# Moving the final gated residual merge of both stages from GpSimd to VectorE, with the matching semaphore waits

A Trainium2 kernel in raw Bass, reviewed for correctness before it was run.

## The reference

~~~python
import numpy as np
import jax
import jax.numpy as jnp
def _softmax(x, axis=-1):
    return jax.nn.softmax(x, axis=axis)
def _gelu(x):
    return jax.nn.gelu(x, approximate=True)
def _silu(x):
    return jax.nn.silu(x)
def _sigmoid(x):
    return jax.nn.sigmoid(x)
def _layernorm(x, axis=-1, eps=1e-05):
    m = jnp.mean(x, axis=axis, keepdims=True)
    v = jnp.var(x, axis=axis, keepdims=True)
    return (x - m) / jnp.sqrt(v + eps)
def _scatter_add(tgt, idx, src, axis=0):
    return tgt.at[idx].add(src)
def _segment_sum(src, seg, n):
    return jax.ops.segment_sum(src, seg, n)
kernel_name = 'mk_recurrent_d2_jaxref_r8_f5b4fe'
def setup_inputs(seed: int=0):
    np.random.seed(seed)
    _w = jnp.asarray
    def _L0_attn_setup():
        import jax, jax.numpy as jnp
        import numpy as np
        import math
        H = 16
        DN = 128
        DR = 64
        DV = 128
        ROPE_BASE = 10000.0
        def _rope_cos_sin(seq_len, dim, dtype):
            inv_freq = 1.0 / ROPE_BASE ** (jnp.arange(0, dim, 2, dtype=jnp.float32) / dim)
            t = jnp.arange(seq_len, dtype=jnp.float32)
            freqs = t[:, None] * inv_freq[None, :]
            return (jnp.cos(freqs).astype(dtype), jnp.sin(freqs).astype(dtype))
        def _apply_rope(x, cos, sin):
            half = x.shape[-1] // 2
            x1, x2 = (x[..., :half], x[..., half:])
            c = cos[None, :, None, :]
            s = sin[None, :, None, :]
            return jnp.concatenate([x1 * c - x2 * s, x1 * s + x2 * c], axis=-1)
        key = jax.random.key(seed)
        ks = jax.random.split(key, 5)
        hidden = 256
        B, S = (1, 256)
        q_size = H * (DN + DR)
        v_size = H * DV
        std = 0.02
        return {'hidden_states': jax.random.normal(ks[0], (B, S, hidden), jnp.float32), 'Wq': jax.random.normal(ks[1], (q_size, hidden), jnp.float32) * std, 'Wk': jax.random.normal(ks[2], (q_size, hidden), jnp.float32) * std, 'Wv': jax.random.normal(ks[3], (v_size, hidden), jnp.float32) * std, 'Wo': jax.random.normal(ks[4], (hidden, v_size), jnp.float32) * std}
    _L0_attn_in = _L0_attn_setup()
    def _L0_ffn_setup():
        import jax, jax.numpy as jnp
        import numpy as np
        DIM = 256
        HID = 704
        ZERO_POINT = 128.0
        def _qlinear(x, wq, scale):
            W = (wq.astype(jnp.float32) - ZERO_POINT) * scale[:, None]
            return jnp.einsum('bsd,hd->bsh', x, W)
        key = jax.random.key(seed)
        ks = jax.random.split(key, 7)
        B, S = (4, 256)
        sg = jax.random.uniform(ks[1], (HID,)) * (0.02 / np.sqrt(DIM)) + 0.0001
        su = jax.random.uniform(ks[3], (HID,)) * (0.02 / np.sqrt(DIM)) + 0.0001
        sd = jax.random.uniform(ks[5], (DIM,)) * (0.02 / np.sqrt(HID)) + 0.0001
        return {'x': jax.random.normal(ks[0], (B, S, DIM), dtype=jnp.float32), 'wq_gate': jax.random.randint(ks[2], (HID, DIM), 0, 32, dtype=jnp.int32), 's_gate': sg, 'wq_up': jax.random.randint(ks[4], (HID, DIM), 0, 32, dtype=jnp.int32), 's_up': su, 'wq_down': jax.random.randint(ks[6], (DIM, HID), 0, 32, dtype=jnp.int32), 's_down': sd}
    _L0_ffn_in = _L0_ffn_setup()
    def _L1_attn_setup():
        import jax, jax.numpy as jnp
        import numpy as np
        EPS = 1e-06
        def rmsnorm(t, w):
            var = jnp.mean(t * t, axis=-1, keepdims=True)
            return t * jax.lax.rsqrt(var + EPS) * w
        key = jax.random.key(seed)
        ks = jax.random.split(key, 6)
        B, L, dim, H = (2, 256, 256, 16)
        D = dim // H
        x = jax.random.normal(ks[0], (B, L, dim), dtype=jnp.float32)
        w_qkv = jax.random.normal(ks[1], (3 * dim, dim), dtype=jnp.float32) * dim ** (-0.5)
        q_norm_w = jnp.ones((D,), dtype=jnp.float32)
        k_norm_w = jnp.ones((D,), dtype=jnp.float32)
        w_proj = jax.random.normal(ks[2], (dim, dim), dtype=jnp.float32) * dim ** (-0.5)
        b_proj = jnp.zeros((dim,), dtype=jnp.float32)
        return {'x': x, 'w_qkv': w_qkv, 'q_norm_w': q_norm_w, 'k_norm_w': k_norm_w, 'w_proj': w_proj, 'b_proj': b_proj}
    _L1_attn_in = _L1_attn_setup()
    def _L1_ffn_setup():
        import jax, jax.numpy as jnp
        import numpy as np
        B, S, H, I, E, TOP_K, NS = (2, 256, 256, 176, 8, 2, 2)
        SI = I * NS
        INIT = 0.02
        key = jax.random.key(seed)
        ks = jax.random.split(key, 9)
        f32 = jnp.float32
        return {'hidden_states': jax.random.normal(ks[0], (B, S, H), f32), 'router_w': jax.random.normal(ks[1], (E, H), f32) * INIT, 'gate_w': jax.random.normal(ks[2], (E, H, I), f32) * INIT, 'up_w': jax.random.normal(ks[3], (E, H, I), f32) * INIT, 'down_w': jax.random.normal(ks[4], (E, I, H), f32) * INIT, 's_gate_w': jax.random.normal(ks[5], (H, SI), f32) * INIT, 's_gate_b': jnp.zeros((SI,), f32), 's_up_w': jax.random.normal(ks[6], (H, SI), f32) * INIT, 's_up_b': jnp.zeros((SI,), f32), 's_down_w': jax.random.normal(ks[7], (SI, H), f32) * INIT, 's_down_b': jnp.zeros((H,), f32)}
    _L1_ffn_in = _L1_ffn_setup()
    _d = {'L0_attn_hidden_states': _L0_attn_in['hidden_states'], 'L0_attn_Wq': _L0_attn_in['Wq'], 'L0_attn_Wk': _L0_attn_in['Wk'], 'L0_attn_Wv': _L0_attn_in['Wv'], 'L0_attn_Wo': _L0_attn_in['Wo'], 'L0_ffn_wq_gate': _L0_ffn_in['wq_gate'], 'L0_ffn_s_gate': _L0_ffn_in['s_gate'], 'L0_ffn_wq_up': _L0_ffn_in['wq_up'], 'L0_ffn_s_up': _L0_ffn_in['s_up'], 'L0_ffn_wq_down': _L0_ffn_in['wq_down'], 'L0_ffn_s_down': _L0_ffn_in['s_down'], 'L1_attn_w_qkv': _L1_attn_in['w_qkv'], 'L1_attn_q_norm_w': _L1_attn_in['q_norm_w'], 'L1_attn_k_norm_w': _L1_attn_in['k_norm_w'], 'L1_attn_w_proj': _L1_attn_in['w_proj'], 'L1_attn_b_proj': _L1_attn_in['b_proj'], 'L1_ffn_router_w': _L1_ffn_in['router_w'], 'L1_ffn_gate_w': _L1_ffn_in['gate_w'], 'L1_ffn_up_w': _L1_ffn_in['up_w'], 'L1_ffn_down_w': _L1_ffn_in['down_w'], 'L1_ffn_s_gate_w': _L1_ffn_in['s_gate_w'], 'L1_ffn_s_gate_b': _L1_ffn_in['s_gate_b'], 'L1_ffn_s_up_w': _L1_ffn_in['s_up_w'], 'L1_ffn_s_up_b': _L1_ffn_in['s_up_b'], 'L1_ffn_s_down_w': _L1_ffn_in['s_down_w'], 'L1_ffn_s_down_b': _L1_ffn_in['s_down_b']}
    _x0 = _d['L0_attn_hidden_states']
    _d['L0_attn_hidden_states'] = jax.random.normal(jax.random.fold_in(jax.random.key(seed), 1), (8, 256, 256), dtype=_x0.dtype)
    del _x0
    return _d
def reference(L0_attn_hidden_states, L0_attn_Wq, L0_attn_Wk, L0_attn_Wv, L0_attn_Wo, L0_ffn_wq_gate, L0_ffn_s_gate, L0_ffn_wq_up, L0_ffn_s_up, L0_ffn_wq_down, L0_ffn_s_down, L1_attn_w_qkv, L1_attn_q_norm_w, L1_attn_k_norm_w, L1_attn_w_proj, L1_attn_b_proj, L1_ffn_router_w, L1_ffn_gate_w, L1_ffn_up_w, L1_ffn_down_w, L1_ffn_s_gate_w, L1_ffn_s_gate_b, L1_ffn_s_up_w, L1_ffn_s_up_b, L1_ffn_s_down_w, L1_ffn_s_down_b):
    def _L0_attn_ref(hidden_states, Wq, Wk, Wv, Wo):
        import jax, jax.numpy as jnp
        import numpy as np
        import math
        H = 16
        DN = 128
        DR = 64
        DV = 128
        ROPE_BASE = 10000.0
        def _rope_cos_sin(seq_len, dim, dtype):
            inv_freq = 1.0 / ROPE_BASE ** (jnp.arange(0, dim, 2, dtype=jnp.float32) / dim)
            t = jnp.arange(seq_len, dtype=jnp.float32)
            freqs = t[:, None] * inv_freq[None, :]
            return (jnp.cos(freqs).astype(dtype), jnp.sin(freqs).astype(dtype))
        def _apply_rope(x, cos, sin):
            half = x.shape[-1] // 2
            x1, x2 = (x[..., :half], x[..., half:])
            c = cos[None, :, None, :]
            s = sin[None, :, None, :]
            return jnp.concatenate([x1 * c - x2 * s, x1 * s + x2 * c], axis=-1)
        B, S, _ = hidden_states.shape
        q = hidden_states @ Wq.T
        k = hidden_states @ Wk.T
        v = hidden_states @ Wv.T
        q_nope = q[:, :, :H * DN].reshape(B, S, H, DN)
        q_rope = q[:, :, H * DN:].reshape(B, S, H, DR)
        k_nope = k[:, :, :H * DN].reshape(B, S, H, DN)
        k_rope = k[:, :, H * DN:].reshape(B, S, H, DR)
        v = v.reshape(B, S, H, DV)
        cos, sin = _rope_cos_sin(S, DR, hidden_states.dtype)
        q_rope = _apply_rope(q_rope, cos, sin)
        k_rope = _apply_rope(k_rope, cos, sin)
        scores = jnp.einsum('bqhd,bkhd->bhqk', q_nope, k_nope) / math.sqrt(DN) + jnp.einsum('bqhd,bkhd->bhqk', q_rope, k_rope) / math.sqrt(DR)
        attn = jax.nn.softmax(scores, axis=-1)
        out = jnp.einsum('bhqk,bkhd->bqhd', attn, v)
        out = out.reshape(B, S, H * DV)
        return out @ Wo.T
    def _L0_ffn_ref(x, wq_gate, s_gate, wq_up, s_up, wq_down, s_down):
        import jax, jax.numpy as jnp
        import numpy as np
        DIM = 256
        HID = 704
        ZERO_POINT = 128.0
        def _qlinear(x, wq, scale):
            W = (wq.astype(jnp.float32) - ZERO_POINT) * scale[:, None]
            return jnp.einsum('bsd,hd->bsh', x, W)
        gate = _qlinear(x, wq_gate, s_gate)
        gate = jax.nn.silu(gate)
        up = _qlinear(x, wq_up, s_up)
        return _qlinear(gate * up, wq_down, s_down)
    def _L1_attn_ref(x, w_qkv, q_norm_w, k_norm_w, w_proj, b_proj):
        import jax, jax.numpy as jnp
        import numpy as np
        EPS = 1e-06
        def rmsnorm(t, w):
            var = jnp.mean(t * t, axis=-1, keepdims=True)
            return t * jax.lax.rsqrt(var + EPS) * w
        B, L, dim = x.shape
        H = 16
        D = dim // H
        qkv = jnp.einsum('bld,ed->ble', x, w_qkv)
        qkv = qkv.reshape(B, L, 3, H, D).transpose(2, 0, 3, 1, 4)
        q, k, v = (qkv[0], qkv[1], qkv[2])
        q = rmsnorm(q, q_norm_w)
        k = rmsnorm(k, k_norm_w)
        scale = D ** (-0.5)
        scores = jnp.einsum('bhqd,bhkd->bhqk', q, k) * scale
        attn = jax.nn.softmax(scores, axis=-1)
        out = jnp.einsum('bhqk,bhkd->bhqd', attn, v)
        out = out.transpose(0, 2, 1, 3).reshape(B, L, dim)
        return jnp.einsum('bld,ed->ble', out, w_proj) + b_proj
    def _L1_ffn_ref(hidden_states, router_w, gate_w, up_w, down_w, s_gate_w, s_gate_b, s_up_w, s_up_b, s_down_w, s_down_b):
        import jax, jax.numpy as jnp
        import numpy as np
        B, S, H, I, E, TOP_K, NS = (2, 256, 256, 176, 8, 2, 2)
        SI = I * NS
        INIT = 0.02
        b, s, h = hidden_states.shape
        x = hidden_states.reshape(-1, h)
        T = x.shape[0]
        num_experts = router_w.shape[0]
        logits = x @ router_w.T
        probs = jax.nn.softmax(logits.astype(jnp.float32), axis=-1)
        topk_w, topk_idx = jax.lax.top_k(probs, TOP_K)
        topk_w = topk_w / jnp.sum(topk_w, axis=-1, keepdims=True)
        combine = jnp.zeros((T, num_experts), probs.dtype)
        combine = combine.at[jnp.arange(T)[:, None], topk_idx].add(topk_w)
        def expert_step(acc, ws):
            gw, uw, dw, ce = ws
            out = jax.nn.silu(x @ gw) * (x @ uw) @ dw
            return (acc + ce[:, None].astype(out.dtype) * out, None)
        moe_out, _ = jax.lax.scan(expert_step, jnp.zeros_like(x), (gate_w, up_w, down_w, combine.T))
        shared = jax.nn.silu(x @ s_gate_w + s_gate_b) * (x @ s_up_w + s_up_b) @ s_down_w + s_down_b
        return (moe_out + shared).reshape(b, s, h)
    x = L0_attn_hidden_states
    xn = _layernorm(x, axis=-1)
    s = _L0_attn_ref(xn, L0_attn_Wq, L0_attn_Wk, L0_attn_Wv, L0_attn_Wo)
    g = _silu(_L0_ffn_ref(xn, L0_ffn_wq_gate, L0_ffn_s_gate, L0_ffn_wq_up, L0_ffn_s_up, L0_ffn_wq_down, L0_ffn_s_down))
    x = x + s * g
    xn = _layernorm(x, axis=-1)
    s = _L1_attn_ref(xn, L1_attn_w_qkv, L1_attn_q_norm_w, L1_attn_k_norm_w, L1_attn_w_proj, L1_attn_b_proj)
    g = _silu(_L1_ffn_ref(xn, L1_ffn_router_w, L1_ffn_gate_w, L1_ffn_up_w, L1_ffn_down_w, L1_ffn_s_gate_w, L1_ffn_s_gate_b, L1_ffn_s_up_w, L1_ffn_s_up_b, L1_ffn_s_down_w, L1_ffn_s_down_b))
    x = x + s * g
    return x
_drawn_inputs = setup_inputs
def setup_inputs(seed=0):
    import zlib
    import numpy as np
    out = dict(_drawn_inputs(seed))
    spreads = {'L1_attn_q_norm_w': (1.0, 0.6),
     'L1_attn_k_norm_w': (1.0, 0.6),
     'L1_attn_b_proj': (0.0, 0.8),
     'L1_ffn_s_gate_b': (0.0, 0.8),
     'L1_ffn_s_up_b': (0.0, 0.8),
     'L1_ffn_s_down_b': (0.0, 0.8)}
    factors = {'L0_attn_Wq': 8.0,
     'L0_attn_Wk': 8.0,
     'L0_attn_Wv': 8.0,
     'L0_attn_Wo': 8.0,
     'L0_ffn_s_gate': 8.0,
     'L0_ffn_s_up': 8.0,
     'L0_ffn_s_down': 8.0,
     'L1_attn_w_qkv': 8.0,
     'L1_attn_w_proj': 8.0,
     'L1_ffn_router_w': 8.0,
     'L1_ffn_gate_w': 8.0,
     'L1_ffn_up_w': 8.0,
     'L1_ffn_down_w': 8.0,
     'L1_ffn_s_gate_w': 8.0,
     'L1_ffn_s_up_w': 8.0,
     'L1_ffn_s_down_w': 8.0}
    for name, (base, spread) in spreads.items():
        noise = np.random.default_rng([zlib.crc32(name.encode()), seed]).standard_normal(out[name].shape)
        drawn = base * np.exp(spread * noise) if base else spread * noise
        out[name] = jnp.asarray(drawn.astype(out[name].dtype))
    for name, factor in factors.items():
        out[name] = (out[name] * factor).astype(out[name].dtype)
    return out
~~~

## The kernel before

This version passed the check below.

Parts that the change does not touch are left out, as marked.

~~~python
from contextlib import ExitStack
import math
import concourse.bass as bass
from concourse import mybir
F32 = mybir.dt.float32
F32R = mybir.dt.float32r
I32 = mybir.dt.int32
ALU = mybir.AluOpType
ACT = mybir.ActivationFunctionType
AX = mybir.AxisListType
P = 128
D = 256
KC = D // P
NTOK, SEQ, BATCH = 2048, 256, 8
NT = NTOK // P
STEP = 512
NSTEP = NTOK // STEP
TT = STEP // P
H, DN, DR, DV = 16, 128, 64, 128
HG = 4
NG = H // HG
HALF = DR // 2
HID = 704
HT = 6
HREST = HID - (HT - 1) * P
H1, D1 = 16, 16
E, I1 = 8, 176
SI = 2 * I1
MW = E * I1 + SI
MT = 14
ME = E * I1 // P
MREST = MW - (MT - 1) * P
LN_EPS, RMS_EPS = 1e-5, 1e-6
SCALE0 = 1.0 / math.sqrt(DN)
SCALE1 = D1 ** -0.5
NSH = MT - ME
TB = SEQ // P
VG, VSTRIDE, VBLK = 4, 160, 640
ROOT_BITS = float(0x5F3759DF - (1 << 22))
NPIECE = MT + KC + 2
NCHUNK, CHUNK = 10, 512
C_RK, C_RQ, C_V, C_QK, C_O = 0, 1, 2, 4, 8
W_R, W_V, W_QK, W_O, W_END = 0, 1024, 2048, 4096, 5120
NST = NG * NSTEP
# ... lines 45 to 49 left out
class Names:
    def __init__(self, nc, ctx, prefix):
        self.nc, self.ctx, self.prefix = nc, ctx, prefix
    def sb(self, name, shape, dt=F32):
        return self.ctx.enter_context(self.nc.sbuf_tensor(self.prefix + name, shape, dt))
    def ps(self, name, shape=(P, 512)):
        return self.ctx.enter_context(self.nc.psum_tensor(self.prefix + name, list(shape), F32))
    def sem(self, name):
        return self.ctx.enter_context(self.nc.semaphore(self.prefix + name))
# ... lines 59 to 103 left out
def stage_first(nc, a, sh, s0, xn_dram, g_dram, wgu_dram, wd_dram, w1_dram, wp_dram):
    wg_in, wu_in, wd_in, scale_in, scale_rest_in, sd_in = (a[k] for k in ("wg", "wu", "wd", "scale", "scale_rest", "sd"))
    STEPS = (2, 3, 0, 1)
    L = HT * NSTEP
    NHID, NRAW, NSPLIT = 3, 4, 3
    PIECES = [("g", i) for i in range(2)] + [("m", i) for i in range(MT)] + [("w", i) for i in range(KC)] + [("p", i) for i in range(2)]
    PIECES = [("g", 0), ("g", 1)] + [x for i in range(8) for x in (("m", i), ("g", i + 2))] + [("m", i) for i in range(8, MT)] \
        + [("w", i) for i in range(KC)] + [("p", i) for i in range(2)]
    PIECE_AT = {}
    for i in range(len(PIECES)):
        PIECE_AT.setdefault(min(3 + i * 20 // len(PIECES), L - 2), []).append(i)
    OUT = {i: j for j, i in enumerate(i for i, x in enumerate(PIECES) if x[0] != "g")}
    OUT_COUNT = {i: sum(32 if PIECES[k][0] == "m" else 16 for k in OUT if k <= i and OUT[k] % NSPLIT == OUT[i] % NSPLIT) for i in OUT}
    AT_OUT = {j: i for i, j in OUT.items()}
    with ExitStack() as ctx:
# ... lines 119 to 133 left out
        T = [n.ps(f"turn{i}") for i in range(KC)]
        G = [n.ps(f"gate{i}") for i in range(2)]
        U = [n.ps(f"up{i}") for i in range(2)]
        Y = [n.ps(f"down{i}") for i in range(2)]
        S = {s: n.sem(s) for s in ("id_in", "own", "consts", "ve_ready", "rs_ready", "xn_ready", "turned", "xs_hi", "xs_lo",
# ... lines 139 to 453 left out
def stage_attention0(nc, a, sh, s0, l1, xn_dram, g_dram, w1_dram, wp_dram, wgu_dram):
    UN = 2 * HG
    N = NST * UN
    NJ = 4
    NRAW = 4
    KDMA, QDMA = 16 * 6, 16 * 4
    FIRST = ["k1", "q2", "k2", "q3", "k3", "q0", "k0", "q1"]
# ... lines 461 to 475 left out
    SLOTS = [(st, u) for st in range(-1, NST + 1) for u in range(UN if st < NST else 3)]
    ORDER = [job for slot in SLOTS for part in slot_jobs(*slot) for job in part]
    JOB = {job: i for i, job in enumerate(ORDER)}
    SPLIT = {job: i for i, job in enumerate(job for job in ORDER if job[0][0] in "qkv")}
    CHUNK_SLOT = []
# ... lines 481 to 483 left out
    CHUNK_AT = {slot: i for i, slot in enumerate(CHUNK_SLOT)}
# ... lines 485 to 494 left out
    LAST = NST - NSTEP
    NCH = NCHUNK * (NG - 1)
    def extra(d, i, g):
        return NCH + 4 * (d - LAST) + 2 * i + g
    def merges(job):
        return job[0][0] == "o" and job[1] >= LAST
    MERGES = {(d, i): 2 * (d - LAST) + i for d in range(LAST, NST) for i in range(2)}
    NEEDS = {"rk0": C_RK, "rq0": C_RQ, "v0": C_V + 1, "q0": C_QK, "k0": C_QK + 1, "q2": C_QK + 2, "k2": C_QK + 3, "o0": C_O + 1}
    with ExitStack() as ctx:
# ... lines 504 to 517 left out
        PJ = [n_.ps(f"job{i}") for i in range(NJ)]
        PS = [n_.ps(f"score{i}") for i in range(2)]
        PT = n_.ps("turn")
        PO = n_.ps("out")
# ... lines 522 to 524 left out
        S = {s: n_.sem(s) for s in (
# ... lines 526 to 539 left out
        with nc.Block() as block:
            @block.sync
            def _(sp):
# ... lines 543 to 545 left out
                def load_chunk(i):
                    if i >= NRAW:
                        sp.wait_ge(S["w_lo"], i - NRAW + 1)
                    sp.dma_start(raw[:, i % NRAW, :], weights[i // NCHUNK + 1, i % NCHUNK]).then_inc(raw_in[i % NRAW], 16)
                def load_chunks(first, count):
                    for i in range(max(first, 0), min(first + count, len(CHUNK_SLOT))):
# ... lines 552 to 571 left out
                def load_rest(d, i):
                    if extra(d, i, 0) - NRAW < NCH:
                        sp.wait_ge(S["w_lo"], extra(d, i, 1) - NRAW + 1)
                    else:
                        sp.wait_ge(S["merged"], MERGES[d, i] - 1)
                    t = (d - LAST) * TT + 2 * i
                    at = extra(d, i, 0) % NRAW
                    sp.dma_start(raw[:, at, :].rearrange("p (t d) -> p t d", t=2),
                                 a["x"][t * P:(t + 2) * P, :].rearrange("(t p) d -> p t d", p=P)).then_inc(raw_in[at], 16)
                    at += 1
                    sp.dma_start(raw[:, at, :], g_dram[d - LAST, :, i]).then_inc(raw_in[at], 16)
                load_chunks(0, NRAW)
                for st in range(-1, NST - 1):
# ... lines 585 to 595 left out
                    if 0 <= st and st + 2 < NST:
                        sp.wait_ge(S["job_full"], JOB[("k3", st)] + 1)
                        load_x(st + 2)
                    stack_q(d, 0)
# ... lines 600 to 607 left out
                    if d % NSTEP == 1 and d > NSTEP:
                        load_chunks(base + 2, 2)
                    if d > LAST:
                        for i in range(2):
                            load_rest(d - 1, i)
                for i in range(2):
                    load_rest(NST - 1, i)
                sp.wait_ge(S["job_full"], JOB["k1", NST - 1] + 1)
                for c in range(KC):
                    sp.dma_start(l1.w[:, :, c].bitcast(F32), w1_dram[c]).then_inc(l1.w_in, 16)
                for i in range(2):
                    sp.dma_start(l1.wp[:, :, 2 * i:2 * i + 2].bitcast(F32).rearrange("p s a d -> p s (a d)"), wp_dram[i]).then_inc(l1.w_in, 16)
                sp.wait_ge(S["job_full"], JOB["k3", NST - 1] + 1)
                for K in range(2):
                    sp.dma_start(l1.wgu[:, K].bitcast(F32), wgu_dram[K]).then_inc(l1.gu_in[K], 16)
                sp.wait_ge(S["merged"], 2 * NSTEP)
            @block.gpsimd
            def _(pool):
                def rotate(d, q, i):
                    r = rot[q]
                    pool.wait_ge(S["job_free"], JOB[(f"r{q}1", d)] + 1)
                    pool.tensor_tensor(r[:, 0, :], r[:, 0, :], r[:, 2, :], ALU.subtract).then_inc(S["rot_add"], 1)
                    pool.tensor_tensor(r[:, 1, :], r[:, 1, :], r[:, 3, :], ALU.add).then_inc(S["rot_add"], 1)
                def rotate_lo(d, q, i):
                    r = rot[q]
                    pool.wait_ge(S["rot_hi"], 2 * d + i + 1)
                    pool.tensor_tensor(r[:, 0:2, :].bitcast(F32R), r[:, 0:2, :], r[:, 2:4, :],
                                       ALU.subtract).then_inc(S["rot_lo"], 1)
                def normalise(n):
                    pool.wait_ge(S["sum_inv"], n + 1)
                    e = pr[:, n % 2]
                    pool.tensor_tensor(e, e, ri[:, n % 2, :].unsqueeze(2).broadcast_to([P, 2, SEQ]), ALU.mult)\
                        .then_inc(S["norm_ready"], 1)
                def merge(d, i):
                    acc = sacc[:, (d - LAST) * TT + 2 * i:(d - LAST) * TT + 2 * i + 2, :]
                    k, at = MERGES[d, i], extra(d, i, 0) % NRAW
                    xg = [raw[:, at + j, :].rearrange("p (t d) -> p t d", t=2) for j in range(2)]
                    for j in range(2):
                        pool.wait_ge(raw_in[at + j], 16 * (extra(d, i, j) // NRAW + 1))
                    pool.wait_ge(S["job_free"], JOB[f"o{i}", d] + 1)
                    pool.tensor_tensor(acc, acc, xg[1], ALU.mult).then_inc(S["gated"], 1)
                    pool.wait_ge(S["gated"], k + 1)
                    pool.tensor_tensor(acc, acc, xg[0], ALU.add).then_inc(S["merged"], 1)
                def pow_x(m):
                    pool.wait_ge(l1.ve_ready, m + 1)
# ... lines 653 to 655 left out
                for st, u in SLOTS:
                    n, q = UN * st + u, rotated(st, u) if st >= 0 else None
                    if q:
                        rotate(st + 1, q, "kq".index(q))
                    if 0 <= n + 1 < N:
                        normalise(n + 1)
                    if q:
                        rotate_lo(st + 1, q, "kq".index(q))
                    if (st, u) in CHUNK_AT:
                        i = CHUNK_AT[st, u]
                        at = slice(CHUNK * (i % NCHUNK), CHUNK * (i % NCHUNK + 1))
                        pool.wait_ge(S["w_hi"], i + 1)
                        pool.tensor_tensor(wl[:, at], raw[:, i % NRAW, :], wh[:, at], ALU.subtract).then_inc(S["w_lo"], 1)
                    if (st, u) in ((NST - 2, 3), (NST - 1, 3)):
                        pow_x(st - (NST - 2))
                    for job in slot_jobs(st, u)[1]:
                        if merges(job):
                            merge(job[1], int(job[0][1]))
            @block.scalar
            def _(act):
                def job_hi(job):
                    name, _ = job
                    if name[0] in "qkv":
                        act.wait_ge(S["job_full"], JOB[job] + 1)
                        act.activation(target(job)[0], PJ[JOB[job] % NJ][:, :], ACT.Copy,
                                       scale=SCALE0 if name[0] == "q" else 1.0).then_inc(S["job_hi"], 1)
                def rot_hi(d, q, i):
                    act.wait_ge(S["rot_add"], 4 * d + 2 * i + 2)
                    act.activation(rot[q][:, 2:4, :].bitcast(F32R), rot[q][:, 0:2, :], ACT.Copy).then_inc(S["rot_hi"], 1)
                def exps(n):
                    act.wait_ge(S["max_ready"], n + 1)
                    if n >= 2:
# ... lines 688 to 700 left out
                for st, u in SLOTS:
# ... lines 702 to 716 left out
                    if (st, u) in CHUNK_AT:
                        i = CHUNK_AT[st, u]
                        act.wait_ge(raw_in[i % NRAW], 16 * (i // NRAW + 1))
                        act.wait_ge(S["job_full"], chunk_free(i))
                        act.activation(wh[:, CHUNK * (i % NCHUNK):CHUNK * (i % NCHUNK + 1)], raw[:, i % NRAW, :], ACT.Copy)\
                           .then_inc(S["w_hi"], 1)
            @block.vector
            def _(dve):
                dve.memset(sk[DR:P, 1, :, :].bitcast(F32), 0.0).then_inc(S["zeroed"], 1)
                def job_out(job):
                    name, d = job
                    bank, i = PJ[JOB[job] % NJ], int(name[-1])
                    if name[0] == "r":
                        q = name[1]
                        half = int(name[2])
                        if half == 0 and d >= 1:
                            for j in range(HG):
                                dve.wait_ge((kstack_in if q == "k" else qstack_in)[j], (KDMA if q == "k" else QDMA) * d)
                        dve.wait_ge(S["job_full"], JOB[job] + 1)
                        for s in range(2):
                            m = dve.tensor_tensor(rot[q][:, 2 * half + s, :].rearrange("p (b n) -> p b n", b=2),
                                                  bank[:, :].rearrange("p (b n) -> p b n", b=2),
                                                  tab[:, 2 * "qk".index(q) + (s if half == 0 else 1 - s), :].unsqueeze(1)
                                                  .broadcast_to([P, 2, SEQ]), ALU.mult)
                        m.then_inc(S["job_free"], 1)
                    elif name[0] == "o":
                        dve.wait_ge(S["job_full"], JOB[job] + 1)
                        at = (d % NSTEP) * TT + 2 * i
                        acc = sacc[:, at:at + 2, :]
# ... lines 746 to 748 left out
                        else:
                            m = dve.tensor_tensor(acc, acc, part, ALU.add)
                        m.then_inc(S["job_free"], 1)
                    else:
                        hi, lo = target(job)
                        dve.wait_ge(S["job_hi"], SPLIT[job] + 1)
                        if name[0] == "q":
                            dve.scalar_tensor_tensor(out=lo, in0=bank[:, :], scalar=SCALE0, in1=hi, op0=ALU.mult, op1=ALU.subtract)\
                               .then_inc(S["job_free"], 1)
                        else:
                            dve.tensor_tensor(lo, bank[:, :], hi, ALU.subtract).then_inc(S["job_free"], 1)
                steps = [0]
                def own(i):
# ... lines 762 to 764 left out
                def stats_x(m):
                    dve.wait_ge(S["merged"], m + 1)
                    if m >= 1:
                        dve.wait_ge(l1.rs_ready, m)
                    stats_rows(dve, own, l1, sacc[:, m * TB:(m + 1) * TB, :]).then_inc(l1.ve_ready, 1)
                def norm_x(m):
                    dve.wait_ge(l1.rs_ready, m + 1)
                    root_rows(dve, own, l1)
                    norm_rows(dve, l1, sacc[:, m * TB:(m + 1) * TB, :]).then_inc(l1.xn_ready, 1)
                def rotate(d, q, i):
                    r = rot[q]
                    dve.wait_ge(S["job_free"], JOB[(f"r{q}1", d)] + 1)
                    dve.tensor_tensor(r[:, 0, :], r[:, 0, :], r[:, 2, :], ALU.subtract).then_inc(S["rot_add"], 1)
                    dve.tensor_tensor(r[:, 1, :], r[:, 1, :], r[:, 3, :], ALU.add).then_inc(S["rot_add"], 1)
                def rotate_lo(d, q, i):
                    r = rot[q]
# ... lines 781 to 797 left out
                        dve.tensor_tensor(ot[:, 1, h % HG, :], PO[:, :], ot[:, 0, h % HG, :], ALU.subtract).then_inc(S["out_free"], 1)
                    if 0 <= n + 1 < N:
                        dve.wait_ge(S["exp_ready"], n + 2)
                        dve.reciprocal(ri[:, (n + 1) % 2, :], sm[:, (n + 1) % 2, :]).then_inc(S["sum_inv"], 1)
                    for job in first:
                        job_out(job)
                    if 0 <= n < N:
                        dve.wait_ge(S["turn_hi"], n + 1)
                        dve.tensor_tensor(pt[:, n % 2, 1, :], PT[:, :], pt[:, n % 2, 0, :], ALU.subtract).then_inc(S["turn_free"], 1)
                    if (st, u) in ((NST - 2, 1), (NST - 1, 1)):
                        stats_x(st - (NST - 2))
                    if (st, u) == (NST - 2, 5):
                        norm_x(0)
                    for job in second:
                        job_out(job)
            @block.tensor
            def _(pe):
                def do_job(job):
                    name, d = job
                    at = JOB[job]
                    if at >= NJ:
                        pe.wait_ge(S["job_free"], at - NJ + 1)
                    if name in NEEDS and d % NSTEP == 0 and d >= NSTEP:
                        pe.wait_ge(S["w_lo"], chunk_count(d // NSTEP, NEEDS[name]))
                    bank = PJ[at % NJ]
                    if name[0] == "o":
                        i = int(name[1])
                        pe.wait_ge(S["out_free"], (d + 1) * HG)
                        for t in range(2):
                            a = (2 * i + t) * P
                            for h in range(HG):
# ... lines 829 to 845 left out
                def scores(n):
# ... lines 847 to 851 left out
                    if bb == 0:
                        pe.wait_ge(S["job_free"], max(JOB[f"q{h}", d], JOB[f"k{h}", d]) + 1)
                        pe.wait_ge(kstack_in[h], KDMA * (d + 1))
                        pe.wait_ge(qstack_in[h], QDMA * (d + 1))
# ... lines 856 to 872 left out
                def values(n):
                    d, h, bb = n // UN, n % UN // 2, n % 2
                    pe.wait_ge(S["turn_free"], n + 1)
                    if bb == 0:
                        if n >= 2:
                            pe.wait_ge(S["out_free"], n // 2)
                        pe.wait_ge(S["job_free"], JOB["v3", d] + 1)
                    for kc in range(2):
                        vv = [v[:, d % 2, s, 2 * bb + kc, h * DV:(h + 1) * DV] for s in range(2)]
# ... lines 882 to 897 left out
def stage_layer1(nc, sh, l1, wgu_dram, wd_dram, ct_dram, out):
    N = BATCH * H1
    L = MT * NSTEP
    NJ, NPS, NSTK, NGU, ND, NCB, NHID = 3, 1, 3, 3, 3, 3, 3
    SLOTS = range(-H1, N + 5)
    T, Q, V, S_, P_, LOG, CMB, GU, DH = 4, 12, 12, 4, 12, 20, 4, 12, 6
    COST = {"T": T, "Q0": Q, "Q1": Q, "V": V, "P0": P_, "P1": P_, "L": LOG, "C": CMB, "G": GU, "U": GU, "D0": DH, "D1": DH}
    UNIT, SLOT_GOAL, EARLY_GOAL = 10, 30.6, 14
# ... lines 906 to 923 left out
    PIECES = [x for K in range(L + 2) for x in (("G", K), ("U", K), ("D0", K - 2), ("D1", K - 2)) if x[1] >= 0 and not (K >= L and x[1] == K)]
# ... lines 925 to 932 left out
    AT = {item: n for n in SLOTS for item in ITEMS[n]}
    ORDER = [("T", 0)] + [item for n in SLOTS for item in ITEMS[n] if item[0][0] != "D"]
    JOB = {item: i for i, item in enumerate(ORDER)}
    U_AT = {n: [K for K in range(L) if AT["U", K] == n] for n in SLOTS}
    HID_AT = {n: [K for K in range(L) if AT["U", K] + 1 == n] for n in SLOTS}
    SUM_AT = {AT["D1", MT * (s + 1) - 1] + 1: s for s in range(NSTEP)}
    MERGE_AT = {max(n + 2, 2 * H1 * (s + 1) + 6) + 2 * i: (s, i) for n, s in SUM_AT.items() for i in range(4)}
# ... lines 940 to 959 left out
    with ExitStack() as ctx:
# ... lines 961 to 981 left out
        y, yt = n_.sb("y", [P, 2, 2 * D]), n_.sb("yt", [P, 2, 2 * D])
        PJ = [n_.ps(f"job{i}") for i in range(NJ)]
        PS = [n_.ps(f"score{i}") for i in range(NPS)]
        PT = n_.ps("turn")
        PO = n_.ps("out")
        Y = [n_.ps(f"down{i}") for i in range(2)]
        job_free = [n_.sem(f"job_free{i}") for i in range(NJ)]
        gu_in = l1.gu_in
        d_in, cb_in = ([n_.sem(f"{s}_in{i}") for i in range(3)] for s in ("d", "cb"))
        ct_stored = [n_.sem(f"ct_stored{i}") for i in range(2)]
        S = {s: n_.sem(s) for s in (
            "own", "consts", "zeroed", "vp_zeroed", "job_full", "xs_hi", "v_hi", "spread",
            "sq_ready", "ms_ready", "newton", "scaled", "weighted", "k_hi", "q_hi", "k_lo", "q_lo",
            "score_full", "max_ready", "exp_ready", "sum_inv", "norm_ready", "turn_full", "turn_hi", "turn_free",
            "pv_done", "out_hi", "out_free", "tanh_ready", "gate_done", "cmul", "hid_hi", "hid_lo", "down_done",
            "lg_exp", "cm_ready", "y_ready", "y_tanh", "y_act", "gated", "merged", "stored")}
        def wait_free(engine, item):
            i = JOB[item]
            engine.wait_ge(job_free[i % NJ], i // NJ + 1)
        def wait_full(engine, item):
            engine.wait_ge(S["job_full"], JOB[item] + 1)
        def bank_of(item):
            return PJ[JOB[item] % NJ] if item in JOB else None
        def free_of(item):
            return job_free[JOB[item] % NJ]
        def tokens(m, t):
            at = (m % 2) * SEQ + t * P
            return slice(at, at + P)
        def heads(t, part, half):
            at = part * D + half * P
            return qk[:, t, at:at + P].rearrange("p (h d) -> p h d", d=D1).unsqueeze(2).broadcast_to([P, 8, 2, D1])
        def half_of(rows, t, half):
            return rows[:, t, 8 * half:8 * half + 8]
        def wait_merged(engine, s):
            engine.wait_ge(S["merged"], 2 * s + 2)
        with nc.Block() as block:
            @block.sync
            def _(sp):
                def load_gu(K):
                    if K >= NGU:
                        sp.wait_ge(S["job_full"], JOB["U", K - NGU] + 1)
                    sp.dma_start(wgu[:, K % NGU].bitcast(F32), wgu_dram[K % MT]).then_inc(gu_in[K % NGU], 16)
                def load_d(K):
# ... lines 1025 to 1028 left out
                    wait_free(sp, ("C", s))
                    if s >= 2:
                        sp.wait_ge(S["cmul"], ME * (s - 1))
                    sp.dma_start(ct_dram[s % 2], ct[:, :]).then_inc(ct_stored[s % 2], 16)
                    sp.wait_ge(ct_stored[s % 2], 16 * (s // 2 + 1))
                def load_cb(K):
                    s, k = step_of(K)
                    j = routed_before(K)
                    if j >= NCB:
                        sp.wait_ge(S["cmul"], j - NCB + 1)
                    for e, lo, hi in experts(k - NSH):
                        sp.dma_start(cb[lo:hi, j % NCB, :], ct_dram[s % 2, e:e + 1, :].broadcast_to([hi - lo, STEP]))\
                          .then_inc(cb_in[j % NCB], 16)
                def store(s):
                    for i in range(2):
                        sp.wait_ge(S["merged"], 2 * s + i + 1)
                        sp.dma_start(out[s, i * 2 * P:(i + 1) * 2 * P].rearrange("(t p) d -> p t d", p=P),
                                     x1[:, s * TT + 2 * i:s * TT + 2 * i + 2, :]).then_inc(S["stored"], 16)
                for K in range(L + 1):
                    if 2 <= K < L:
                        load_gu(K)
                    if K >= 1:
                        load_d(K - 1)
                    s, k = step_of(K)
                    if k == NSH + 1 and s < NSTEP:
                        store_combine(s)
                    if K >= 1 and not is_shared(K - 1):
                        load_cb(K - 1)
                    if K >= 26 and (K - 26) % MT == 0:
                        store((K - 26) // MT)
                store(NSTEP - 1)
                sp.wait_ge(S["stored"], 32 * NSTEP)
            @block.gpsimd
            def _(pool):
# ... lines 1063 to 1108 left out
                def hid_lo(K):
                    pool.wait_ge(S["hid_hi"], K + 1)
                    pool.tensor_tensor(hid[:, K % NHID, 1, :], ga[:, K % 2, :], hid[:, K % NHID, 0, :], ALU.subtract).then_inc(S["hid_lo"], 1)
                def gate_out(s, i):
                    yy = y[:, i, :].rearrange("p (t d) -> p t d", t=2)
                    pool.wait_ge(S["y_act"], 2 * s + i + 1)
                    wait_free(pool, ("P1", 2 * s + i))
                    pool.tensor_tensor(yy, yy, s1[:, s % 2, 2 * i:2 * i + 2, :], ALU.mult).then_inc(S["gated"], 1)
                def merge(s, i):
                    at = slice(s * TT + 2 * i, s * TT + 2 * i + 2)
                    yy = y[:, i, :].rearrange("p (t d) -> p t d", t=2)
                    pool.wait_ge(S["gated"], 2 * s + i + 1)
                    pool.tensor_tensor(x1[:, at, :], x1[:, at, :], yy, ALU.add).then_inc(S["merged"], 1)
                pool.memset(three_halves[:, :], 1.5).then_inc(S["consts"], 1)
                pool.wait_ge(S["consts"], 1)
# ... lines 1124 to 1134 left out
                            spread(b + 1, (u - 6 + 1) // 5)
                    if u == 2 and 0 <= b < BATCH:
                        spread(b, 3)
                    if u == 15 and 0 <= b + 1 and b + 3 < BATCH:
                        pow_x(b + 3)
                    if n in MERGE_AT and MERGE_AT[n][0] < NSTEP - 1:
                        s, i = MERGE_AT[n]
                        (merge if i % 2 else gate_out)(s, i // 2)
                    if 0 <= n + 1 < N:
                        normalise(n + 1)
                    for K in HID_AT[n]:
                        hid_lo(K)
                    for K in U_AT[n]:
                        if not is_shared(K):
                            combine(K)
                for i in range(2):
                    gate_out(NSTEP - 1, i)
                    merge(NSTEP - 1, i)
            @block.scalar
            def _(act):
                def job_out(item):
                    name, m = item
                    bank = bank_of(item)
                    if name == "T":
                        wait_full(act, item)
                        act.activation(xs[:, m // 2 % 2, 0, :, (m % 2) * SEQ:(m % 2 + 1) * SEQ],
                                       bank[:, :].rearrange("p (c n) -> p c n", c=KC), ACT.Copy).then_inc(S["xs_hi"], 1)
                    elif name == "V":
                        wait_full(act, item)
                        if m >= 1:
                            act.wait_ge(S["spread"], VG * m)
                        act.activation(vc[:, 0].rearrange("p t h d -> p (t h d)"), bank[:, :], ACT.Copy).then_inc(S["v_hi"], 1)
                    elif name[0] == "Q":
# ... lines 1168 to 1228 left out
                def out_hi(g):
                    act.wait_ge(S["pv_done"], 4 * g + 4)
                    if g >= VG:
                        wait_full(act, ("P1", g // VG - 1))
                    act.activation(ot[:, 0, g % VG, :], PO[:, 0:SEQ], ACT.Copy).then_inc(S["out_hi"], 1)
                def hid_hi(K):
# ... lines 1235 to 1240 left out
                    act.activation(hid[:, K % NHID, 0, :], ga[:, K % 2, :], ACT.Copy).then_inc(S["hid_hi"], 1)
                def y_tanh(s):
                    for i in range(2):
                        act.wait_ge(S["y_ready"], 2 * s + i + 1)
                        act.activation(yt[:, i, :], y[:, i, :], ACT.Tanh, scale=0.5).then_inc(S["y_tanh"], 1)
                job_out(("T", 0))
                for n in SLOTS:
# ... lines 1248 to 1257 left out
                    if r == 1 and 0 <= s < NSTEP:
                        wait_free(act, ("L", s))
                        act.activation(lg[:, :, :], lg[:, :, :], ACT.Exp).then_inc(S["lg_exp"], 1)
                    if n >= 6 and (n - 6) % 4 == 0 and (n - 6) // 4 < VG * BATCH:
                        out_hi((n - 6) // 4)
# ... lines 1263 to 1273 left out
            def _(dve):
# ... lines 1275 to 1279 left out
                def stats_x(m):
                    dve.wait_ge(l1.rs_ready, m)
                    stats_rows(dve, own, l1, x1[:, m * TB:(m + 1) * TB, :]).then_inc(l1.ve_ready, 1)
                def norm_x(m):
                    dve.wait_ge(l1.rs_ready, m + 1)
# ... lines 1285 to 1287 left out
                def job_out(item):
# ... lines 1289 to 1319 left out
                    elif name == "G":
                        if is_shared(m):
# ... lines 1322 to 1324 left out
                            dve.scalar_tensor_tensor(out=ga[:, m % 2, :], in0=gt[:, m % 2, :], scalar=1.0, in1=gz[:, :],
                                                     op0=ALU.add, op1=ALU.mult).then_inc(S["gate_done"], 1)
                        else:
                            dve.wait_ge(S["tanh_ready"], routed_before(m) + 1)
                            if m >= 2:
                                dve.wait_ge(S["hid_lo"], m - 1)
                            dve.scalar_tensor_tensor(out=ga[:, m % 2, :], in0=gt[:, m % 2, :], scalar=1.0, in1=bank[:, :],
                                                     op0=ALU.add, op1=ALU.mult).then_inc(free_of(item), 1)
                    elif name == "U":
                        wait_full(dve, item)
                        if is_shared(m):
                            dve.wait_ge(S["gate_done"], shared_before(m) + 1)
                            dve.scalar_tensor_tensor(out=ga[:, m % 2, :], in0=bank[:, :], scalar=sh.bias[:, m % MT, 1:2],
                                                     in1=ga[:, m % 2, :], op0=ALU.add, op1=ALU.mult).then_inc(free_of(item), 1)
                        else:
                            wait_free(dve, ("G", m))
# ... lines 1341 to 1362 left out
                def routing(s, part):
                    if part == 0:
                        dve.wait_ge(S["lg_exp"], s + 1)
                        own(dve.tensor_reduce(m1[:, :], lg[:, :, :], AX.X, ALU.max))
                        own(dve.tensor_tensor(eq[:, :, :], lg[:, :, :], rows(m1[:, :]), ALU.is_equal))
# ... lines 1368 to 1379 left out
                    else:
# ... lines 1381 to 1383 left out
                        if s >= 1:
                            wait_full(dve, ("C", s - 1))
                        dve.tensor_tensor(oh[:, :, :], oh2[:, :, :], rows(m1[:, :]), ALU.mult).then_inc(S["cm_ready"], 1)
                def out_lo(g):
                    dve.wait_ge(S["out_hi"], g + 1)
                    dve.tensor_tensor(ot[:, 1, g % VG, :], PO[:, 0:SEQ], ot[:, 0, g % VG, :], ALU.subtract).then_inc(S["out_free"], 1)
                def y_sum(s):
                    for i in range(2):
                        dve.wait_ge(S["down_done"], 2 * (MT * (s + 1) - 1) + i + 1)
                        if s >= 1:
                            dve.wait_ge(S["merged"], 2 * (s - 1) + i + 1)
                        dve.tensor_tensor(y[:, i, :].rearrange("p (t d) -> p t d", t=2), Y[i][:, :].rearrange("p (t d) -> p t d", t=2),
                                          sh.db[:, :].unsqueeze(1).broadcast_to([P, 2, D]), ALU.add).then_inc(S["y_ready"], 1)
                def y_act(s):
                    for i in range(2):
                        dve.wait_ge(S["y_tanh"], 2 * s + i + 1)
                        dve.scalar_tensor_tensor(out=y[:, i, :], in0=yt[:, i, :], scalar=1.0, in1=y[:, i, :],
                                                 op0=ALU.add, op1=ALU.mult).then_inc(S["y_act"], 1)
                job_out(("T", 0))
                norm_x(1)
# ... lines 1404 to 1429 left out
                            scale_rows(b + 1)
                        if u in (8, 12):
                            k_lo(b + 1, (u - 8) // 4)
                    s, r = divmod(n + 12, 2 * H1)
                    if r in (1, 2, 3) and 0 <= s < NSTEP:
                        routing(s, r - 1)
                    for item in first:
                        job_out(item)
                    if 0 <= n + 1 < N:
                        dve.wait_ge(S["exp_ready"], n + 2)
                        dve.reciprocal(ri[:, (n + 1) % 3, :], sm[:, (n + 1) % 3, :]).then_inc(S["sum_inv"], 1)
                    for item in second:
                        job_out(item)
                if SLOTS[-1] in SUM_AT:
                    y_act(SUM_AT[SLOTS[-1]])
            @block.tensor
            def _(pe):
                def do_item(item):
                    name, m = item
                    if name[0] == "D":
                        half = int(name[1])
                        s, k = step_of(m)
                        pe.wait_ge(S["hid_lo"], m + 1)
                        pe.wait_ge(d_in[m % ND], 16 * (m // ND + 1))
                        if k == 0 and s >= 1:
                            pe.wait_ge(S["y_ready"], 2 * (s - 1) + half + 1)
                        wh, wl = (wd[:, m % ND, q, :] for q in range(2))
                        for tt in (2 * half, 2 * half + 1):
                            o = Y[half][:, (tt % 2) * D:(tt % 2 + 1) * D]
                            hh, hl = (hid[:, m % NHID, q, tt * P:(tt + 1) * P] for q in range(2))
                            pe.matmul(o, hh, wh, start=(k == 0 and tt % 2 == 0), stop=False, skip_group_check=True)
# ... lines 1461 to 1465 left out
                    if at >= NJ:
                        pe.wait_ge(job_free[at % NJ], at // NJ)
                    bank = PJ[at % NJ]
                    if name == "T":
# ... lines 1470 to 1505 left out
                    elif name == "C":
                        pe.wait_ge(S["cm_ready"], m + 1)
                        for t in range(TT):
                            i = pe.transpose(bank[0:E, t * P:(t + 1) * P], oh[:, t, :], ident[:, :])
# ... lines 1510 to 1571 left out
def program(nc, a, out):
    xn0 = nc.dram_tensor("xn0_scratch", [NSTEP, P, 2, KC, STEP], F32, kind="Internal").ap()
    g0 = nc.dram_tensor("g0_scratch", [NSTEP, P, 2, 2 * D], F32, kind="Internal").ap()
    w1 = nc.dram_tensor("w1_scratch", [KC, P, 2, 3 * D], F32, kind="Internal").ap()
    wp = nc.dram_tensor("wp_scratch", [2, P, 2, 2 * D], F32, kind="Internal").ap()
    wgu = nc.dram_tensor("wgu_scratch", [MT, P, 2, 2 * D], F32, kind="Internal").ap()
    wd = nc.dram_tensor("wd_scratch", [MT, P, 2, D], F32, kind="Internal").ap()
    ct = nc.dram_tensor("ct_scratch", [2, E, STEP], F32, kind="Internal").ap()
# ... lines 1580 to 1599 left out
def rope_tables():
# ... lines 1601 to 1603 left out
    cos, sin = (np.tile(f(angle.astype(np.float64)), (HG, 1)) for f in (np.cos, np.sin))
# ... lines 1605 to 1626 left out
def kernel(**inputs):
# ... lines 1628 to 1634 left out
    data = {
# ... lines 1636 to 1643 left out
        "norm_w": _np.concatenate([_np.tile(i["L1_attn_q_norm_w"], H1), _np.tile(i["L1_attn_k_norm_w"], H1)])[None],
# ... lines 1645 to 1656 left out
    for name, value in data.items():
        arrays["in_" + name] = _np.ascontiguousarray(value)
        args[name] = nc.dram_tensor("in_" + name, value.shape, _mybir.dt.from_np(value.dtype), kind="ExternalInput").ap()
    out = nc.dram_tensor("out_x", (NSTEP, STEP, D), F32, kind="ExternalOutput").ap()
# ... lines 1661 to 1664 left out
~~~

## The change

At the end of the first attention stage and at the end of the second layer, the last two token tiles are gated and added to the residual after all other work has drained. The change takes this last pair of elementwise operations from GpSimd and gives it to VectorE, which is faster on two-input operations and is the engine that has just produced the operands. GpSimd keeps the other seven merges of each stage. The SyncEngine waits are lowered or redirected, and a new semaphore `last_merged` releases the final store.

~~~diff
--- before.py
+++ after.py
@@ -619,9 +619,9 @@
                     sp.dma_start(l1.wp[:, :, 2 * i:2 * i + 2].bitcast(F32).rearrange("p s a d -> p s (a d)"), wp_dram[i]).then_inc(l1.w_in, 16)
                 sp.wait_ge(S["job_full"], JOB["k3", NST - 1] + 1)
                 for K in range(2):
                     sp.dma_start(l1.wgu[:, K].bitcast(F32), wgu_dram[K]).then_inc(l1.gu_in[K], 16)
-                sp.wait_ge(S["merged"], 2 * NSTEP)
+                sp.wait_ge(S["merged"], 2 * NSTEP - 1)
             @block.gpsimd
             def _(pool):
                 def rotate(d, q, i):
                     r = rot[q]
@@ -668,9 +668,9 @@
                         pool.tensor_tensor(wl[:, at], raw[:, i % NRAW, :], wh[:, at], ALU.subtract).then_inc(S["w_lo"], 1)
                     if (st, u) in ((NST - 2, 3), (NST - 1, 3)):
                         pow_x(st - (NST - 2))
                     for job in slot_jobs(st, u)[1]:
-                        if merges(job):
+                        if merges(job) and job != ("o1", NST - 1):
                             merge(job[1], int(job[0][1]))
             @block.scalar
             def _(act):
                 def job_hi(job):
@@ -809,8 +809,16 @@
                     if (st, u) == (NST - 2, 5):
                         norm_x(0)
                     for job in second:
                         job_out(job)
+                last = NSTEP * TT - 2
+                at = extra(NST - 1, 1, 0) % NRAW
+                xg = [raw[:, at + j, :].rearrange("p (t d) -> p t d", t=2) for j in range(2)]
+                for j in range(2):
+                    dve.wait_ge(raw_in[at + j], 16 * (extra(NST - 1, 1, j) // NRAW + 1))
+                dve.wait_ge(S["job_free"], JOB["o1", NST - 1] + 1)
+                own(dve.tensor_tensor(sacc[:, last:, :], sacc[:, last:, :], xg[1], ALU.mult))
+                own(dve.tensor_tensor(sacc[:, last:, :], sacc[:, last:, :], xg[0], ALU.add))
             @block.tensor
             def _(pe):
                 def do_job(job):
                     name, d = job
@@ -993,9 +1001,9 @@
             "own", "consts", "zeroed", "vp_zeroed", "job_full", "xs_hi", "v_hi", "spread",
             "sq_ready", "ms_ready", "newton", "scaled", "weighted", "k_hi", "q_hi", "k_lo", "q_lo",
             "score_full", "max_ready", "exp_ready", "sum_inv", "norm_ready", "turn_full", "turn_hi", "turn_free",
             "pv_done", "out_hi", "out_free", "tanh_ready", "gate_done", "cmul", "hid_hi", "hid_lo", "down_done",
-            "lg_exp", "cm_ready", "y_ready", "y_tanh", "y_act", "gated", "merged", "stored")}
+            "lg_exp", "cm_ready", "y_ready", "y_tanh", "y_act", "gated", "merged", "last_merged", "stored")}
         def wait_free(engine, item):
             i = JOB[item]
             engine.wait_ge(job_free[i % NJ], i // NJ + 1)
         def wait_full(engine, item):
@@ -1040,9 +1048,12 @@
                         sp.dma_start(cb[lo:hi, j % NCB, :], ct_dram[s % 2, e:e + 1, :].broadcast_to([hi - lo, STEP]))\
                           .then_inc(cb_in[j % NCB], 16)
                 def store(s):
                     for i in range(2):
-                        sp.wait_ge(S["merged"], 2 * s + i + 1)
+                        if (s, i) == (NSTEP - 1, 1):
+                            sp.wait_ge(S["last_merged"], 1)
+                        else:
+                            sp.wait_ge(S["merged"], 2 * s + i + 1)
                         sp.dma_start(out[s, i * 2 * P:(i + 1) * 2 * P].rearrange("(t p) d -> p t d", p=P),
                                      x1[:, s * TT + 2 * i:s * TT + 2 * i + 2, :]).then_inc(S["stored"], 16)
                 for K in range(L + 1):
                     if 2 <= K < L:
@@ -1146,11 +1157,10 @@
                         hid_lo(K)
                     for K in U_AT[n]:
                         if not is_shared(K):
                             combine(K)
-                for i in range(2):
-                    gate_out(NSTEP - 1, i)
-                    merge(NSTEP - 1, i)
+                gate_out(NSTEP - 1, 0)
+                merge(NSTEP - 1, 0)
             @block.scalar
             def _(act):
                 def job_out(item):
                     name, m = item
@@ -1441,8 +1451,14 @@
                     for item in second:
                         job_out(item)
                 if SLOTS[-1] in SUM_AT:
                     y_act(SUM_AT[SLOTS[-1]])
+                last = NT - 2
+                yy = y[:, 1, :].rearrange("p (t d) -> p t d", t=2)
+                dve.wait_ge(S["y_act"], 2 * NSTEP)
+                wait_free(dve, ("P1", BATCH - 1))
+                own(dve.tensor_tensor(yy, yy, s1[:, (NSTEP - 1) % 2, 2:4, :], ALU.mult))
+                dve.tensor_tensor(x1[:, last:, :], x1[:, last:, :], yy, ALU.add).then_inc(S["last_merged"], 1)
             @block.tensor
             def _(pe):
                 def do_item(item):
                     name, m = item
~~~

## The check

The check is the build for the chip, then a run in the instruction-level simulator with its race detector on. The run must end, and the outputs must be finite and agree with the reference within bounds. The ways it can end:

A. it passes
B. a data race: two accesses to the same memory (SBUF, PSUM or DRAM) that nothing orders, a PSUM bank conflict among them
C. a semaphore race: a wait that different increments can meet, or an increment or clear that is not ordered with a wait and can change what the wait sees
D. deadlock or hang: instructions wait on each other for ever, whether the build finds the cycle, the simulator stops, or the run times out
E. NaN or inf turns up in an output or on the way
F. wrong values: finite, but they differ from the reference by more than the check allows
G. a read of memory that was never written or still holds another tile's data, or an access out of bounds
H. the build refuses the kernel: no space, an operand or instruction that the hardware rules do not allow, or a check of the builder such as low-precision accumulation
I. the chip stops the program with an error

## The review, before the run

**Attention stage, the merge itself.** The skipped job is `("o1", NST - 1)`, with MERGES index 2·3+1 = 7.
- GpSimd addressed rows 3·4+2 = 14 to 16. The new code uses `last = NSTEP * TT - 2` = 14 and an open slice, which is the same range in a 16-row `sacc`.
- The order is preserved: multiply by `xg[1]` (g), then add `xg[0]` (x).

**Raw buffers.** `extra(NST - 1, 1, 0)` = 30+12+2 = 44, so `at` = 0 and the tiles are raw 0 and 1.
- The wait is 16·(44//4+1) = 192.
- Ring slot 0 receives chunks 0, 4, …, 28 (eight loads) and extras 32, 36, 40 and 44 (four loads). That makes twelve loads, so 192 is reached exactly and only by the last one.
- Slot 1 works the same way with 45.
- The load that refills these slots waits for `MERGES[d, i] - 1` = 6. That means merge 5 (extras 40 and 41) has finished reading them. All six of those merges remain on GpSimd.

**RAW on `sacc` within VectorE.** The `o1` job's add increments `job_free`, and the tail waits `JOB["o1", NST - 1] + 1` before multiplying. Program order alone would not make this safe, but the wait does. `own(...)` then separates multiply from add and also completes the add. `stats_rows` and `root_rows` already use the same helper.

**End of block.** SyncEngine now waits for `2 * NSTEP - 1` = 7, and GpSimd makes 7 increments. VectorE cannot leave the block before its own add is done, so the next stage and the reuse of `raw` stay ordered. The other visible waits on this `merged` ask for at most 6 (`load_rest`) and 2 (`stats_x`).

**Deadlock in this stage.** The VectorE tail comes after all of its slots. It needs `load_rest(NST - 1, 1)`, which depends only on merges 0 to 5 and is issued before the late `job_full` waits on SyncEngine. There is no cycle.

**Layer 1 counts.** GpSimd does six merges in its loop and `merge(NSTEP - 1, 0)` in its tail, so `gated` and `merged` both end at 7.
- `store` asks for 2·3+0+1 = 7 for the first half and `last_merged` ≥ 1 for the second. Each value is reached.
- `y_sum` asks for at most 2·2+1+1 = 6.
- `wait_merged(engine, s)` would need 8 if it were called with s = 3. Its call sites are not shown. Its natural use is recycling the two-deep `s1`, which stops at s = 1.

**Layer 1 data.** `y[:, 1, :]` is written by `y_act(3)` on VectorE. The tail waits `S["y_act"]` ≥ 8, which is exactly the last increment.
- `s1[:, (NSTEP - 1) % 2, 2:4, :]` equals the old 2i:2i+2 slice at i = 1.
- `("P1", BATCH - 1)` equals the old `("P1", 2 * s + i)` = 7, so the same increment orders the projection write.
- `own` separates the multiply from the final add. The add carries `last_merged`, and the store DMA waits for that.
- GpSimd works concurrently on rows 12 to 13 and `y[:, 0]`, which are disjoint from rows 14 to 15 and `y[:, 1]`.

**Legality and numerics.** The moved operations are fp32 `tensor_tensor` with all operands in SBUF, starting at partition 0. They touch no PSUM. The arithmetic and its order are unchanged. One more semaphore leaves the visible layer-1 set below the 256 on the core, of which some are reserved.

**Python scoping.** `last`, `at`, `xg` and `yy` become locals of the VectorE functions. `job_out` in the attention stage assigns its own `at`. A clash would need a hidden helper reading an outer variable of the same name, which is unlikely.

**Least trusted place.** It is any unseen wait that still expects `merged` to reach 8 in either stage. Such a wait would hang, but no visible consumer needs it except the two that were edited.

Chances: A 93%, B 2%, C 1%, D 2%, E 0.3%, F 0.7%, G 0.3%, H 0.6%, I 0.1%.

Forecast: A

## The result

The version passed the check. It also gave the right result on a Trainium2 chip.

## Which parts matter

Each of these was run through the same check:

- the change without its part at lines 623 to 623 (from `sp.wait_ge(S["merged"], 2 * NSTEP)`) of the kernel before: deadlocked ("DeadlockException: Deadlock detected! / simulate(): machine quiescent with 5 timeline(s) still parked — deadlock: /   core 0 I-12359: parked on SemWait { wait: SyncWait { sync_type: semaphore, id: 191, ant_name: Some("a0_merged"), wait_mode: sem_ge_imm, wait_value: Some(8), wait_reg: None }, receive_overhead_ns: 0 }")
- the change without its part at lines 1044 to 1044 (from `sp.wait_ge(S["merged"], 2 * s + i + 1)`) of the kernel before: deadlocked ("DeadlockException: Deadlock detected! / simulate(): machine quiescent with 5 timeline(s) still parked — deadlock: /   core 0 I-12736: parked on SemWait { wait: SyncWait { sync_type: semaphore, id: 243, ant_name: Some("l1_merged"), wait_mode: sem_ge_imm, wait_value: Some(8), wait_reg: None }, receive_overhead_ns: 0 }")
- the change without its part at lines 1150 to 1445 (from `for i in range(2):`) of the kernel before: deadlocked ("DeadlockException: Deadlock detected! / simulate(): machine quiescent with 5 timeline(s) still parked — deadlock: /   core 0 I-12736: parked on SemWait { wait: SyncWait { sync_type: semaphore, id: 244, ant_name: Some("l1_last_merged"), wait_mode: sem_ge_imm, wait_value: Some(1), wait_reg: None }, receive_overhead_ns: 0 }")

## Why

The change moves one producer in each stage to another engine. That is safe only if every wait on the moved increments can still be met and the orderings GpSimd used to give are rebuilt on VectorE.

**Counts in the attention stage.** GpSimd now skips `("o1", NST - 1)`, so it increments `merged` 7 times. SyncEngine's last wait in the stage is `sp.wait_ge(S["merged"], 2 * NSTEP - 1)`, which asks for 7. With that line left at `2 * NSTEP`, the run deadlocked on `a0_merged` with `wait_value: Some(8)`: the waiter is SyncEngine's closing wait, and no instruction was left that could supply the eighth increment.

**Counts in layer 1.** GpSimd does six merges in its loop (three steps, two halves) and one in its tail, again 7. `store` asks for 2·3+0+1 = 7 for the first half of the last step. For the second half it waits for `last_merged`.
- With the old wait in `store`, SyncEngine parked on `l1_merged` at 8, which never comes.
- Without the GpSimd and VectorE tail edits, it parked on `l1_last_merged` at 1. The wait was there but its only increment was not.

These three runs show that producer and waiter had to move together. The pass of the whole change shows that no left-out wait still needs an eighth `merged`.

**Data arriving for the attention tail.** `extra(NST - 1, 1, 0)` is 44, so `xg` sits in raw slots 0 and 1 and the wait is for 192. Slot 0 gets eight chunks and four extra loads, twelve in all; 12·16 = 192, so only the last load meets the wait. That load itself waits for `merged` at 6, after merge 5 has read the slot. Dropping the `raw_in` waits would leave nothing in the tail to order its reads after that DMA (not run).

**Read after write on `sacc`.** The `o1` job adds into rows 14 and 15 on VectorE, and the tail multiplies the same rows. Program order on one engine does not close this: the Trainium skill's page "VectorE: DVE Perf Modes" says a dependent next operation with no semaphore was measured to read stale data. The line that closes it is `dve.wait_ge(S["job_free"], JOB["o1", NST - 1] + 1)`. Between multiply and add stands `own(...)`. Its body is left out, so its wait is inferred from its use with dependent operations elsewhere.

**Layer 1 data.** `dve.wait_ge(S["y_act"], 2 * NSTEP)` asks for 8, the last of eight increments. `wait_free(dve, ("P1", BATCH - 1))` names item 7, which the old `("P1", 2 * s + i)` also named. The final add carries `last_merged`, and the store DMA waits for it. GpSimd may work at that time on rows 12 and 13 and on `y[:, 0]`, which are disjoint.

**Numbers.** The operands, dtype and order (multiply, then add) are unchanged.

**Not settled.** No run removed a single wait or `own` from the new tails (one run left out the whole layer-1 tail), so the need for each rests on reading; the full version passed with the race detector on. No run shows whether the change is faster.

## On a chip

A simulator pass alone does not show how a same-engine read after write behaves on silicon, where the Trainium skill's page "VectorE: DVE Perf Modes" reports stale reads when no semaphore stands between. Here the version also gave the right result on a Trainium2 chip. How many chip runs stand behind that, and any change in time, is not shown.

## The review in hindsight

The forecast was right. What decided it was the recount after the move: "GpSimd makes 7 increments" against each remaining wait, together with "`last_merged` ≥ 1 for the second". The three runs with a part left out deadlock at the values this recount implies: 8 on each stage's `merged`, and 1 on `last_merged`.

The place it trusted least was an unseen wait for 8. That was the right kind of worry, since a single stale wait does hang the kernel, and the pass closes it.

The ring-slot count of twelve loads and 192 holds when recounted, as does the remark that program order on VectorE would not protect `sacc` without the `job_free` wait. One step rests on inference: that `own` separates multiply from add was taken from its use elsewhere, as its body is not printed.

## What to carry to other kernels

When an operation moves to another engine, recount every increment of the semaphore it used to raise and check every wait on it. In the runs above, one wait left at the old total, or a new wait whose increment was missing, hung the kernel. Then check the dependency that became same-engine: the Trainium skill's VectorE page says program order there does not make a read after write safe, so a semaphore wait or an explicit drain must stand between the two.
